# A change to a kernel

A Trainium2 kernel in Tile for eight cores. Each change is traced through the code before it is run; then its result is given, and at the end why.

## The inputs

From the reference program:

~~~python
kernel_name = 'mk_flamingo_gated_d1_seqx_r4_7ec5dc'
~~~

The reference program's inputs, by name, type and shape, before any split over the cores:

~~~text
x: bfloat16 [32, 112, 256]
ctx_512: bfloat16 [32, 375, 128]
g_xattn: bfloat16 [1]
g_ffn: bfloat16 [1]
L0_xattn_Wq: bfloat16 [256, 256]
L0_xattn_bq: bfloat16 [256]
L0_xattn_Wk: bfloat16 [128, 256]
L0_xattn_bk: bfloat16 [256]
L0_xattn_Wv: bfloat16 [128, 256]
L0_xattn_bv: bfloat16 [256]
L0_xattn_Wo: bfloat16 [256, 256]
L0_xattn_bo: bfloat16 [256]
L0_ffn_Wg: bfloat16 [256, 8]
L0_ffn_W1: bfloat16 [8, 256, 1024]
L0_ffn_b1: bfloat16 [8, 1024]
L0_ffn_W2: bfloat16 [8, 1024, 256]
L0_ffn_b2: bfloat16 [8, 256]
~~~

## The kernel

This version passes the check below.

~~~python
import numpy as np
import ml_dtypes
import concourse.bass as bass
from concourse import mybir
dt = mybir.dt
AF = mybir.ActivationFunctionType
ALU = mybir.AluOpType
AX = mybir.AxisListType
BF, F32 = dt.bfloat16, dt.float32
ALL = ("core_a", "core_b", "hbm")
NB, LQ, LK, DM, DI, NH, DK = 4, 112, 375, 256, 128, 16, 16
KC = 125
NTOK, CAP, FF = 3584, 896, 1024
ROUNDS = 5
BIG = 8192.0
def input_shard_spec():
    return {
        "x": (ALL, None, None),
        "ctx_512": (ALL, None, None),
        "L0_ffn_W1": (ALL, None, None),
        "L0_ffn_b1": (ALL, None),
        "L0_ffn_W2": (ALL, None, None),
        "L0_ffn_b2": (ALL, None),
    }
def _tables():
    p = np.arange(128)
    bf = np.zeros((128, 704), np.float32)
    bf[:, 0:128] = np.eye(128)
    bf[:, 128:256] = np.arange(128)[None, :]
    bf[:, 256:384] = 1.0
    lt = (p[:, None] % 16 == 0) & (p[:, None] // 16 < p[None, :] // 16)
    bf[:, 384:512] = lt
    rowid = np.zeros((128, 32), np.int64)
    for b in range(4):
        for r in range(8):
            rowid[:, b * 8 + r] = r * 448 + np.minimum(p, 111) * 4 + b
    bf[:, 512:544] = rowid // 64
    bf[:, 544:576] = rowid % 64
    bf[:, 576:592] = (p[:, None] % 16) == np.arange(16)[None, :]
    bf[:, 592:599] = np.arange(7)[None, :]
    f = np.zeros((128, 160), np.float32)
    f[:, 0:128] = np.eye(128)
    f[:, 128] = (p // 16) % 2 == 0
    f[:, 129] = (p // 16) % 2 == 1
    f[:, 130] = 224.0 * (p // 16) + BIG - 1.0
    for k in range(ROUNDS):
        f[:, 132 + k] = 2.0 / 17.0 ** (k + 1)
        f[:, 140 + k] = (p % 16 + 1) * 2.0 / 17.0 ** (k + 1)
    return bf.astype(ml_dtypes.bfloat16), f
def kernel(tc, ins, outs):
    nc = tc.nc
    v, a, g, t, sp = nc.vector, nc.scalar, nc.gpsimd, nc.tensor, nc.sync
    tb_np, tf_np = _tables()
    tb_d = nc.inline_tensor(tb_np, name="tabb")
    tf_d = nc.inline_tensor(tf_np, name="tabf")
    Hall = nc.dram_tensor("h_all", [NTOK, DM], BF)
    Dd = nc.dram_tensor("d_own", [NTOK, DM], BF)
    Hv = Hall[:, :].rearrange("(r p b) f -> r p b f", r=8, p=LQ)
    Dv = Dd[:, :].rearrange("(s p b) f -> s p b f", s=8, p=LQ)
    RG = [list(range(8))]
    with tc.sbuf_pool(name="sb", bufs=1) as sb, tc.psum_pool(name="ps", bufs=1) as ps:
        def S(shape, dtype, name, bufs=1):
            return sb.tile(shape, dtype, name=name, tag=name, bufs=bufs)
        def W(shape, dtype, name):
            return ps.tile(shape, dtype, name=name, tag="w", bufs=4)
        x_sb = S([LQ, NB, DM], BF, "x_sb")
        ctx = S([KC, 12, DI], BF, "ctx")
        wk = S([128, DM], BF, "wk")
        wv = S([128, DM], BF, "wv")
        wq = S([128, 2, DM], BF, "wq")
        wo = S([128, 2, DM], BF, "wo")
        tb = S([128, 704], BF, "tb")
        tf = S([128, 160], F32, "tf")
        wg = S([128, 2, 8], BF, "wg")
        bqc = S([128, 2], BF, "bqc")
        bkc = S([128, 2], BF, "bkc")
        bvc = S([128, 2], BF, "bvc")
        bor = S([1, DM], BF, "bor")
        gg = S([128, 2], BF, "gg")
        w1 = S([128, 2, FF], BF, "w1")
        w2 = S([128, 8, DM], BF, "w2")
        b1c = S([128, 8], BF, "b1c")
        b2r = S([1, DM], BF, "b2r")
        ctx_v = ins["ctx_512"][:, :, :].rearrange("b (c p) d -> p (b c) d", p=KC)
        sp.dma_start(ctx[:, 0:3, :], ctx_v[:, 0:3, :])
        a.dma_start(x_sb[:], ins["x"][:, :, :].rearrange("b p d -> p b d"))
        sp.dma_start(tb[:], tb_d[:, :])
        a.dma_start(wk[:], ins["L0_xattn_Wk"][:, :])
        a.dma_start(wq[:], ins["L0_xattn_Wq"][:, :].rearrange("(c p) n -> p c n", p=128))
        sp.dma_start(ctx[:, 3:12, :], ctx_v[:, 3:12, :])
        sp.dma_start(tf[:], tf_d[:, :])
        sp.dma_start(wv[:], ins["L0_xattn_Wv"][:, :])
        sp.dma_start(bkc[:], ins["L0_xattn_bk"][:].rearrange("(c p) -> p c", p=128))
        sp.dma_start(bqc[:], ins["L0_xattn_bq"][:].rearrange("(c p) -> p c", p=128))
        g.dma_start(gg[:, 0:1], ins["g_xattn"][:].rearrange("(o n) -> o n", o=1).broadcast_to([128, 1]))
        g.dma_start(gg[:, 1:2], ins["g_ffn"][:].rearrange("(o n) -> o n", o=1).broadcast_to([128, 1]))
        sp.dma_start(bvc[:], ins["L0_xattn_bv"][:].rearrange("(c p) -> p c", p=128))
        sp.dma_start(wo[:], ins["L0_xattn_Wo"][:, :].rearrange("(c p) n -> p c n", p=128))
        sp.dma_start(bor[:], ins["L0_xattn_bo"][:].rearrange("(o n) -> o n", o=1))
        sp.dma_start(wg[:], ins["L0_ffn_Wg"][:, :].rearrange("(c p) n -> p c n", p=128))
        sp.dma_start(w1[:], ins["L0_ffn_W1"][0, :, :].rearrange("(c p) n -> p c n", p=128))
        sp.dma_start(w2[:], ins["L0_ffn_W2"][0, :, :].rearrange("(c p) n -> p c n", p=128))
        sp.dma_start(b1c[:], ins["L0_ffn_b1"][0, :].rearrange("(c p) -> p c", p=128))
        sp.dma_start(b2r[:], ins["L0_ffn_b2"][:, :])
        ident, iota128 = tb[:, 0:128], tb[:, 128:256]
        onesm, ltri = tb[:, 256:384], tb[:, 384:512]
        thi, tlo = tb[:, 512:544], tb[:, 544:576]
        maskj, iota7 = tb[:, 576:592], tb[:, 592:599]
        identf = tf[:, 0:128]
        pid = v.partition_id()
        vpad = S([KC, 12, NH, 32], BF, "vpad")
        zt = S([128, 1792], BF, "zt")
        g.memset(vpad[:], 0.0)
        g.memset(vpad[:, :, :, DK : DK + 1], 1.0)
        g.memset(zt[:], 0.0)
        for i in range(4):
            sp.dma_start(Dd[896 * i : 896 * (i + 1), :].rearrange("(p r) f -> p (r f)", p=128), zt[:])
        a.preload_act_table_set("natural_log_exp_and_others")
        fin = S([LQ, NB, 8, DM], BF, "fin")
        L = S([128, NB, LQ], F32, "L")
        Lr = S([128, NB * LQ], F32, "Lr")
        Rcv = S([LQ, NB, 8, DM], BF, "Rcv")
        cm = tc.collective(replica_groups=RG, shared_outs=[Hall[:, :], Lr[:], Rcv[:], fin[:]], sems=13)
        with cm as cc:
            s_h, s_l, s_d, s_f = cc.sems[0:4], cc.sems[4], cc.sems[5:9], cc.sems[9:13]
            bq2 = S([128, 2], F32, "bq2")
            bk2 = S([128, 2], F32, "bk2")
            b12 = S([128, 8], F32, "b12")
            tg = S([128, 2], F32, "tg")
            v.tensor_copy(bq2[:], bqc[:])
            v.tensor_copy(bk2[:], bkc[:])
            v.tensor_copy(b12[:], b1c[:])
            v.tensor_scalar(tg[:], gg[:], 2.0, 60.0, ALU.mult, ALU.min)
            a.activation(tg[:], tg[:], AF.Exp)
            v.tensor_scalar(tg[:], tg[:], 1.0, None, ALU.add)
            v.reciprocal(tg[:], tg[:])
            v.tensor_scalar(tg[:], tg[:], -2.0, 1.0, ALU.mult, ALU.add)
            def layernorm(src, dst, nm):
                st = S([LQ, 6], F32, nm + "st", 2)
                mv = S([LQ, 2], F32, nm + "mv", 2)
                rs = S([LQ, 1], F32, nm + "rs", 2)
                v.bn_stats(st[:], src)
                v.bn_aggr(mv[:], st[:])
                v.tensor_scalar(rs[:], mv[:, 1:2], 1e-5, None, ALU.add)
                a.activation(rs[:], rs[:], AF.Ln)
                a.activation(rs[:], rs[:], AF.Exp, scale=-0.5)
                v.tensor_scalar(dst, src, mv[:, 0:1], rs[:], ALU.subtract, ALU.mult)
            xnT = S([128, 2, NB, LQ], BF, "xnT")
            for b in range(NB):
                xn = S([LQ, DM], BF, "xn", 2)
                layernorm(x_sb[:, b, :], xn[:], "l1")
                pt = W([128, 2, LQ], BF, "ptx")
                for c in range(2):
                    t.transpose(pt[:, c, :], xn[:, 128 * c : 128 * c + 128], ident[:LQ, :LQ])
                v.tensor_copy(xnT[:, :, b, :], pt[:])
            qp = S([128, 2, 2, NB, LQ], BF, "qp")
            for hh in range(2):
                pq = W([128, NB * LQ], F32, "pq")
                for c in range(2):
                    t.matmul(pq[:], wq[:, c, 128 * hh : 128 * hh + 128], xnT[:, c].rearrange("p b i -> p (b i)"), start=c == 0, stop=c == 1)
                for par in range(2):
                    v.tensor_scalar(qp[:, hh, par].rearrange("p b i -> p (b i)"), pq[:], bq2[:, hh : hh + 1], tf[:, 128 + par : 129 + par], ALU.add, ALU.mult)
            ctxT = S([128, 12, KC], BF, "ctxT")
            kT = S([128, 2, 12, KC], BF, "kT")
            def load_ctx(b):
                pt = W([128, 3, 128], BF, "ptc")
                for c in range(3):
                    t.transpose(pt[:, c, :KC], ctx[:, 3 * b + c, :], ident[:KC, :KC])
                v.tensor_copy(ctxT[:, 3 * b : 3 * b + 3, :], pt[:, :, :KC])
                for hh in range(2):
                    pk = W([128, 3 * KC], F32, "pk")
                    t.matmul(pk[:], wk[:, 128 * hh : 128 * hh + 128], ctxT[:, 3 * b : 3 * b + 3, :].rearrange("p c k -> p (c k)"), start=True, stop=True)
                    v.tensor_scalar(kT[:, hh, 3 * b : 3 * b + 3, :].rearrange("p c k -> p (c k)"), pk[:], bk2[:, hh : hh + 1], None, ALU.add)
            def load_v(b):
                for c in range(3):
                    pv = W([KC, DM], F32, "pv")
                    t.matmul(pv[:], ctxT[:, 3 * b + c, :], wv[:], start=True, stop=True)
                    v.tensor_copy(vpad[:, 3 * b + c, :, 0:DK], pv[:].rearrange("p (h d) -> p h d", h=NH))
            x1 = S([LQ, NB, DM], F32, "x1")
            hrow = S([LQ, NB, DM], BF, "hrow")
            hT = S([128, 2, NB, LQ], BF, "hT")
            bo2 = S([1, DM], BF, "bo2")
            ones1 = onesm[0:1, 0:128]
            wgr = S([128, 2, 8, 16], BF, "wgr")
            def scores(b, pT):
                for c in range(3):
                    for u in range(2):
                        st = ps.tile([KC, 2, 512], F32, name="st", tag="st", bufs=2)
                        for hh in range(2):
                            for j in range(2):
                                r0 = 32 * (2 * u + j)
                                t.matmul(
                                    st[:, j, 224 * hh : 224 * hh + 224].rearrange("p (a i) -> p a i", a=2),
                                    kT[r0 : r0 + 32, hh, 3 * b + c, :],
                                    qp[r0 : r0 + 32, hh, :, b, :],
                                    start=True,
                                    stop=True,
                                    tile_position=(r0, 0),
                                )
                        a.activation(pT[:, c, u].rearrange("p j x -> p j x"), st[:, :, 0:448], AF.Exp, scale=0.25)
            def finish(b, pT):
                po = W([128, 4, LQ], F32, "po")
                for G in range(4):
                    for c in range(3):
                        for j in range(4):
                            h = 4 * G + j
                            hh, pr, par = h // 8, (h % 8) // 2, h % 2
                            u, jj = pr // 2, pr % 2
                            off = 224 * hh + 112 * par
                            t.matmul(
                                po[32 * j : 32 * j + 32, G, :],
                                vpad[:, 3 * b + c, h, :],
                                pT[:, c, u, jj, off : off + 112],
                                start=c == 0,
                                stop=c == 2,
                                tile_position=(0, 32 * j),
                            )
                oT = S([128, 4, LQ], BF, "oT", 2)
                v.tensor_copy(oT[:], po[:])
                pn = W([LQ, 4, 4, 32], BF, "pn")
                for G in range(4):
                    t.transpose(pn[:, G].rearrange("p j d -> p (j d)"), oT[:, G, :], ident)
                rc = S([LQ, 16], F32, "rc", 2)
                pn2 = pn[:].rearrange("p g j d -> p (g j) d")
                v.reciprocal(rc[:], pn2[:, :, DK])
                at = S([LQ, NH, DK], BF, "at", 2)
                v.tensor_tensor(at[:], pn2[:, :, 0:DK], rc[:].unsqueeze(2).broadcast_to([LQ, NH, DK]), ALU.mult)
                pa = W([128, 2, LQ], BF, "pa")
                for c in range(2):
                    t.transpose(pa[:, c, :], at[:].rearrange("p h d -> p (h d)")[:, 128 * c : 128 * c + 128], ident[:LQ, :LQ])
                aT = S([128, 2, LQ], BF, "aT", 2)
                v.tensor_copy(aT[:], pa[:])
                py = W([LQ, DM], F32, "py")
                for c in range(2):
                    t.matmul(py[:], aT[:, c, :], wo[:, c, :], start=c == 0, stop=False)
                t.matmul(py[:], ones1[:, :LQ], bo2[:], start=False, stop=True)
                v.scalar_tensor_tensor(x1[:, b, :], py[:], tg[:LQ, 0:1], x_sb[:, b, :], ALU.mult, ALU.add)
                layernorm(x1[:, b, :], hrow[:, b, :], "l2")
                i0 = cc.remote_dma_broadcast_einops(Hv[:, :, b], hrow[:, b], remote_sem=s_h[b], repeat="R p f -> S R p f", exact_deps=True)
                cc.wait_inc(s_h[b], i0, acquire=[Hall[:, :]])
                ph = W([128, 2, LQ], BF, "ph")
                for c in range(2):
                    t.transpose(ph[:, c, :], hrow[:, b, 128 * c : 128 * c + 128], ident[:LQ, :LQ])
                v.tensor_copy(hT[:, :, b, :], ph[:])
                pl = W([128, LQ], F32, "pl")
                for c in range(2):
                    t.matmul(pl[:], wgr[:, c].rearrange("p e j -> p (e j)"), hT[:, c, b, :], start=c == 0, stop=c == 1)
                v.tensor_copy(L[:, b, :], pl[:])
            load_ctx(0)
            pTs = [S([KC, 3, 2, 2, 448], BF, "pT", 2) for _ in range(1)]
            scores(0, pTs[0])
            load_v(0)
            load_ctx(1)
            pb = W([1, DM], F32, "pb")
            for c in range(2):
                t.matmul(pb[:], bvc[:, c : c + 1], wo[:, c, :], start=c == 0, stop=c == 1)
            v.tensor_tensor(bo2[:], pb[:], bor[:], ALU.add)
            v.tensor_copy(wgr[:], wg[:].unsqueeze(3).broadcast_to([128, 2, 8, 16]))
            wgc = S([128, 2, 1], BF, "wgc")
            v.tensor_copy(wgc[:], wg[:, :, bass.ds(pid, 1)])
            wg2 = S([128, 2], F32, "wg2")
            v.tensor_tensor(wg2[:], wgc[:].rearrange("p c o -> p (c o)"), wgc[:].rearrange("p c o -> p (c o)"), ALU.mult)
            wgs = S([128, 1], BF, "wgs")
            v.tensor_tensor(wgs[:], wg2[:, 0:1], wg2[:, 1:2], ALU.add)
            pw = W([128, 1], F32, "pw")
            t.matmul(pw[:], onesm, wgs[:], start=True, stop=True)
            rr = S([128, 1], F32, "rr")
            v.tensor_scalar(rr[:], pw[:], 1e-20, None, ALU.add)
            a.activation(rr[:], rr[:], AF.Ln)
            a.activation(rr[:], rr[:], AF.Exp, scale=0.5)
            v.tensor_scalar(rr[:], rr[:], 16.3, None, ALU.mult)
            lo = S([128, 1], F32, "lo")
            v.tensor_scalar(lo[:], rr[:], -1.0, None, ALU.mult)
            stp = S([128, ROUNDS], F32, "stp")
            jst = S([128, ROUNDS], F32, "jst")
            v.tensor_scalar(stp[:], tf[:, 132 : 132 + ROUNDS], rr[:], None, ALU.mult)
            v.tensor_scalar(jst[:], tf[:, 140 : 140 + ROUNDS], rr[:], None, ALU.mult)
            for b in range(NB):
                if b + 1 < NB:
                    nxt = S([KC, 3, 2, 2, 448], BF, "pT", 2)
                    pTs.append(nxt)
                    scores(b + 1, nxt)
                finish(b, pTs[b])
                if b + 1 < NB:
                    load_v(b + 1)
                if b + 2 < NB:
                    load_ctx(b + 2)
            il = cc.remote_dma_broadcast_einops(Lr[:], L[:].rearrange("p b i -> p (b i)"), remote_sem=s_l, rearrange="R (S p) f -> S (R p) f")
            cc.wait_inc(s_l, il, acquire=[Lr[:]])
            a.preload_act_table(AF.Gelu)
            junk = S([128, 448], BF, "junk")
            j16 = S([128, 16], BF, "j16")
            for k in range(ROUNDS):
                thr = S([128, 1], F32, "thr", 2)
                cnt = S([128, 1], F32, "cnt", 2)
                cmj = S([128, 16], BF, "cmj", 2)
                m = S([128, 1], F32, "m", 2)
                v.tensor_tensor(thr[:], lo[:], jst[:, k : k + 1], ALU.add)
                v.tensor_scalar(junk[:], Lr[:], thr[:], -224.0, ALU.is_ge, ALU.add, accum_out=cnt[:])
                v.tensor_scalar(cmj[:], maskj, cnt[:], None, ALU.mult)
                pc = W([128, 16], F32, "pc")
                t.matmul(pc[:], onesm, cmj[:], start=True, stop=True)
                v.tensor_scalar(j16[:], pc[:], -896.0, 0.0, ALU.is_ge, ALU.add, accum_out=m[:])
                lo2 = S([128, 1], F32, "lo2", 2)
                v.scalar_tensor_tensor(lo2[:], m[:], stp[:, k : k + 1], lo[:], ALU.mult, ALU.add)
                lo = lo2
            mask = S([128, 448], F32, "mask")
            cnt = S([128, 1], F32, "cnt", 2)
            v.tensor_scalar(mask[:], Lr[:], lo[:], -224.0, ALU.is_ge, ALU.add, accum_out=cnt[:])
            cb = S([128, 1], BF, "cb")
            v.tensor_copy(cb[:], cnt[:])
            po_ = W([128, 1], F32, "po_")
            t.matmul(po_[:], ltri, cb[:], start=True, stop=True)
            off = S([128, 1], F32, "off")
            v.tensor_tensor(off[:], po_[:], tf[:, 130:131], ALU.add)
            onesf = S([128, 448], BF, "onesf")
            g.memset(onesf[:], 1.0)
            cs = S([128, 448], F32, "cs")
            v.tensor_tensor_scan(cs[:], onesf[:], mask[:], off[:], ALU.mult, ALU.add)
            pos = S([128, NB, LQ], F32, "pos")
            v.scalar_tensor_tensor(pos[:].rearrange("p b i -> p (b i)"), mask[:], -BIG, cs[:], ALU.mult, ALU.add)
            pp = W([LQ, NB, 8, 16], F32, "pp")
            for b in range(NB):
                t.transpose(pp[:, b].rearrange("p r j -> p (r j)"), pos[:, b, :], identf)
            posi = S([LQ, 32], dt.int32, "posi")
            v.tensor_copy(posi[:].rearrange("p (b r) -> p b r", b=NB), pp[:, :, :, 0])
            hii = S([LQ, 32], dt.int32, "hii")
            loi = S([LQ, 32], dt.int32, "loi")
            v.tensor_scalar(hii[:], posi[:], 7, None, ALU.logical_shift_right)
            v.tensor_scalar(loi[:], posi[:], 127, None, ALU.bitwise_and)
            hif = S([LQ, 32], BF, "hif")
            lof = S([LQ, 32], F32, "lof")
            v.tensor_copy(hif[:], hii[:])
            v.tensor_copy(lof[:], loi[:])
            bm = S([LQ, 32, 7], BF, "bm")
            v.tensor_tensor(bm[:], hif[:].unsqueeze(2).broadcast_to([LQ, 32, 7]), iota7[:LQ].unsqueeze(1).broadcast_to([LQ, 32, 7]), ALU.is_equal)
            b14 = S([LQ, 32, 2, 7], BF, "b14")
            v.tensor_tensor(b14[:, :, 0, :], bm[:], thi[:LQ].unsqueeze(2).broadcast_to([LQ, 32, 7]), ALU.mult)
            v.tensor_tensor(b14[:, :, 1, :], bm[:], tlo[:LQ].unsqueeze(2).broadcast_to([LQ, 32, 7]), ALU.mult)
            pi = W([128, 2, 7], F32, "pi")
            for c in range(32):
                ac = S([LQ, 128], BF, "ac", 8)
                v.tensor_scalar(ac[:], iota128[:LQ], lof[:, c : c + 1], None, ALU.is_equal)
                t.matmul(pi[:].rearrange("p a k -> p (a k)"), ac[:], b14[:, c].rearrange("p a k -> p (a k)"), start=c == 0, stop=c == 31)
            il_ = S([128, 7], F32, "il_")
            v.tensor_copy(il_[:], pi[:, 1, :])
            idx = S([128, 7], dt.uint32, "idx")
            v.scalar_tensor_tensor(idx[:], pi[:, 0, :], 64.0, il_[:], ALU.mult, ALU.add)
            yg = S([128, 7, DM], BF, "yg")
            for k in range(7):
                g.indirect_dma_start(yg[:, k, :], None, Hall[:, :], bass.IndirectOffsetOnAxis(ap=idx[:, k : k + 1], axis=0))
            xT = S([128, 2, CAP], BF, "xT")
            gt = S([128, 7], F32, "gt")
            groups = [(0, 2), (2, 4), (4, 7)]
            scat = []
            for k0, k1 in groups:
                N = 128 * (k1 - k0)
                pg = W([128, 4], F32, "pg")
                for k in range(k0, k1):
                    pt = W([128, 2, 128], BF, "ptg")
                    for c in range(2):
                        t.transpose(pt[:, c, :], yg[:, k, 128 * c : 128 * c + 128], ident)
                    v.tensor_copy(xT[:, :, 128 * k : 128 * k + 128], pt[:])
                    for c in range(2):
                        t.matmul(pg[:, k - k0 : k - k0 + 1], xT[:, c, 128 * k : 128 * k + 128], wgc[:, c, :], start=c == 0, stop=c == 1)
                hid = S([128, 8, 384], BF, "hid", 2)
                for f2 in range(4):
                    pf = ps.tile([128, 2, 512], F32, name="pf", tag="st", bufs=2)
                    for ff in range(2):
                        f = 2 * f2 + ff
                        for c in range(2):
                            t.matmul(pf[:, ff, 0:N], w1[:, c, 128 * f : 128 * f + 128], xT[:, c, 128 * k0 : 128 * k1], start=c == 0, stop=c == 1)
                        a.activation(hid[:, f, 0:N], pf[:, ff, 0:N], AF.Gelu, bias=b12[:, f : f + 1])
                a.activation(gt[:, k0:k1], pg[:, 0 : k1 - k0], AF.Tanh, scale=0.5)
                v.tensor_scalar(gt[:, k0:k1], gt[:, k0:k1], 0.5, 0.5, ALU.mult, ALU.add)
                v.tensor_scalar(gt[:, k0:k1], gt[:, k0:k1], tg[:, 1:2], None, ALU.mult)
                for k in range(k0, k1):
                    py = W([128, DM], F32, "py2")
                    for f in range(8):
                        t.matmul(py[:], hid[:, f, 128 * (k - k0) : 128 * (k - k0) + 128], w2[:, f, :], start=f == 0, stop=False)
                    t.matmul(py[:], ones1, b2r[:], start=False, stop=True)
                    ys = S([128, DM], BF, "ys", 4)
                    v.tensor_scalar(ys[:], py[:], gt[:, k : k + 1], None, ALU.mult)
                    sc = g.indirect_dma_start(Dd[:, :], bass.IndirectOffsetOnAxis(ap=idx[:, k : k + 1], axis=0), ys[:], None)
                    for o in scat:
                        tc.declare_no_dep(sc.ins, o.ins, reason="scatter rows are disjoint")
                    scat.append(sc)
            for b in range(NB):
                i3 = cc.remote_dma_broadcast_einops(Rcv[:, b], Dv[:, :, b], remote_sem=s_d[b], rearrange="R S p f -> S p R f")
                cc.wait_inc(s_d[b], i3, acquire=[Rcv[:, b]])
            res = S([LQ, NB, DM], BF, "res")
            for b in range(NB):
                pr = W([LQ, DM], F32, "pr")
                for r in range(8):
                    t.matmul(pr[:], ident[:LQ, :LQ], Rcv[:, b, r, :], start=r == 0, stop=r == 7)
                v.tensor_tensor(res[:, b, :], pr[:], x1[:, b, :], ALU.add)
                i5 = cc.remote_dma_broadcast_einops(fin[:, b], res[:, b], remote_sem=s_f[b], repeat="R p f -> S p R f")
                cc.wait_inc(s_f[b], i5, acquire=[fin[:, b]])
                ov = outs[0][:, :, :].rearrange("(r b) p f -> p b r f", r=8)
                sp.dma_start(ov[:, b], fin[:, b])
~~~

## The check

Each version is built for the chip and then run in the instruction-level simulator with its race detector on. The run must end, and the outputs must be finite and agree with the reference within bounds. A version can fail by a data race, a semaphore race, a deadlock, NaN or inf, wrong values, a read of memory that it has not written, or a refusal by the build. The simulator fills memory that was never written with NaN and refuses most reads of bytes that still belong to an earlier tile. Tile gives a tile its slot at its first write; tiles of one tag take their slots in the order in which the code first writes them, while other ready work may be reordered; a deadlock over slots is found when the kernel is built.

## Change 1, to the kernel above

~~~diff
--- before.py
+++ after.py
@@ -62,7 +62,9 @@
         def S(shape, dtype, name, bufs=1):
             return sb.tile(shape, dtype, name=name, tag=name, bufs=bufs)
         def W(shape, dtype, name):
-            return ps.tile(shape, dtype, name=name, tag="w", bufs=4)
+            return ps.tile(shape, dtype, name=name, tag="w", bufs=2)
+        def W2(shape, dtype, name):
+            return ps.tile(shape, dtype, name=name, tag="po", bufs=2)
         x_sb = S([LQ, NB, DM], BF, "x_sb")
         ctx = S([KC, 12, DI], BF, "ctx")
         wk = S([128, DM], BF, "wk")
@@ -73,7 +75,6 @@
         tf = S([128, 160], F32, "tf")
         wg = S([128, 2, 8], BF, "wg")
         bqc = S([128, 2], BF, "bqc")
-        bkc = S([128, 2], BF, "bkc")
         bvc = S([128, 2], BF, "bvc")
         bor = S([1, DM], BF, "bor")
         gg = S([128, 2], BF, "gg")
@@ -81,142 +82,152 @@
         w2 = S([128, 8, DM], BF, "w2")
         b1c = S([128, 8], BF, "b1c")
         b2r = S([1, DM], BF, "b2r")
+        zt = S([128, 1792], BF, "zt")
+        vpad = S([KC, 12, NH, 32], BF, "vpad")
+        half = S([LQ, 1], F32, "half")
+        eps = S([LQ, 1], F32, "eps")
         ctx_v = ins["ctx_512"][:, :, :].rearrange("b (c p) d -> p (b c) d", p=KC)
-        sp.dma_start(ctx[:, 0:3, :], ctx_v[:, 0:3, :])
-        a.dma_start(x_sb[:], ins["x"][:, :, :].rearrange("b p d -> p b d"))
-        sp.dma_start(tb[:], tb_d[:, :])
+        x_v = ins["x"][:, :, :].rearrange("b p d -> p b d")
+        sp.dma_start(x_sb[:, 0:1, :], x_v[:, 0:1, :])
+        a.dma_start(ctx[:, 0:3, :], ctx_v[:, 0:3, :])
+        sp.dma_start(tb[:, 0:128], tb_d[:, 0:128])
         a.dma_start(wk[:], ins["L0_xattn_Wk"][:, :])
-        a.dma_start(wq[:], ins["L0_xattn_Wq"][:, :].rearrange("(c p) n -> p c n", p=128))
+        sp.dma_start(wq[:], ins["L0_xattn_Wq"][:, :].rearrange("(c p) n -> p c n", p=128))
+        g.dma_start(bqc[:], ins["L0_xattn_bq"][:].rearrange("(c p) -> p c", p=128))
+        sp.dma_start(tf[:], tf_d[:, :])
+        sp.dma_start(x_sb[:, 1:4, :], x_v[:, 1:4, :])
         sp.dma_start(ctx[:, 3:12, :], ctx_v[:, 3:12, :])
-        sp.dma_start(tf[:], tf_d[:, :])
         sp.dma_start(wv[:], ins["L0_xattn_Wv"][:, :])
-        sp.dma_start(bkc[:], ins["L0_xattn_bk"][:].rearrange("(c p) -> p c", p=128))
-        sp.dma_start(bqc[:], ins["L0_xattn_bq"][:].rearrange("(c p) -> p c", p=128))
-        g.dma_start(gg[:, 0:1], ins["g_xattn"][:].rearrange("(o n) -> o n", o=1).broadcast_to([128, 1]))
-        g.dma_start(gg[:, 1:2], ins["g_ffn"][:].rearrange("(o n) -> o n", o=1).broadcast_to([128, 1]))
         sp.dma_start(bvc[:], ins["L0_xattn_bv"][:].rearrange("(c p) -> p c", p=128))
         sp.dma_start(wo[:], ins["L0_xattn_Wo"][:, :].rearrange("(c p) n -> p c n", p=128))
         sp.dma_start(bor[:], ins["L0_xattn_bo"][:].rearrange("(o n) -> o n", o=1))
+        sp.dma_start(gg[:, 0:1], ins["g_xattn"][:].rearrange("(o n) -> o n", o=1).broadcast_to([128, 1]))
+        sp.dma_start(gg[:, 1:2], ins["g_ffn"][:].rearrange("(o n) -> o n", o=1).broadcast_to([128, 1]))
+        sp.dma_start(tb[:, 128:704], tb_d[:, 128:704])
         sp.dma_start(wg[:], ins["L0_ffn_Wg"][:, :].rearrange("(c p) n -> p c n", p=128))
-        sp.dma_start(w1[:], ins["L0_ffn_W1"][0, :, :].rearrange("(c p) n -> p c n", p=128))
-        sp.dma_start(w2[:], ins["L0_ffn_W2"][0, :, :].rearrange("(c p) n -> p c n", p=128))
-        sp.dma_start(b1c[:], ins["L0_ffn_b1"][0, :].rearrange("(c p) -> p c", p=128))
-        sp.dma_start(b2r[:], ins["L0_ffn_b2"][:, :])
         ident, iota128 = tb[:, 0:128], tb[:, 128:256]
         onesm, ltri = tb[:, 256:384], tb[:, 384:512]
         thi, tlo = tb[:, 512:544], tb[:, 544:576]
         maskj, iota7 = tb[:, 576:592], tb[:, 592:599]
         identf = tf[:, 0:128]
-        pid = v.partition_id()
-        vpad = S([KC, 12, NH, 32], BF, "vpad")
-        zt = S([128, 1792], BF, "zt")
-        g.memset(vpad[:], 0.0)
-        g.memset(vpad[:, :, :, DK : DK + 1], 1.0)
-        g.memset(zt[:], 0.0)
-        for i in range(4):
-            sp.dma_start(Dd[896 * i : 896 * (i + 1), :].rearrange("(p r) f -> p (r f)", p=128), zt[:])
-        a.preload_act_table_set("natural_log_exp_and_others")
         fin = S([LQ, NB, 8, DM], BF, "fin")
         L = S([128, NB, LQ], F32, "L")
         Lr = S([128, NB * LQ], F32, "Lr")
         Rcv = S([LQ, NB, 8, DM], BF, "Rcv")
+        a.preload_act_table(AF.Exp)
         cm = tc.collective(replica_groups=RG, shared_outs=[Hall[:, :], Lr[:], Rcv[:], fin[:]], sems=13)
         with cm as cc:
             s_h, s_l, s_d, s_f = cc.sems[0:4], cc.sems[4], cc.sems[5:9], cc.sems[9:13]
-            bq2 = S([128, 2], F32, "bq2")
-            bk2 = S([128, 2], F32, "bk2")
-            b12 = S([128, 8], F32, "b12")
-            tg = S([128, 2], F32, "tg")
-            v.tensor_copy(bq2[:], bqc[:])
-            v.tensor_copy(bk2[:], bkc[:])
-            v.tensor_copy(b12[:], b1c[:])
-            v.tensor_scalar(tg[:], gg[:], 2.0, 60.0, ALU.mult, ALU.min)
-            a.activation(tg[:], tg[:], AF.Exp)
-            v.tensor_scalar(tg[:], tg[:], 1.0, None, ALU.add)
-            v.reciprocal(tg[:], tg[:])
-            v.tensor_scalar(tg[:], tg[:], -2.0, 1.0, ALU.mult, ALU.add)
-            def layernorm(src, dst, nm):
-                st = S([LQ, 6], F32, nm + "st", 2)
-                mv = S([LQ, 2], F32, nm + "mv", 2)
-                rs = S([LQ, 1], F32, nm + "rs", 2)
-                v.bn_stats(st[:], src)
-                v.bn_aggr(mv[:], st[:])
-                v.tensor_scalar(rs[:], mv[:, 1:2], 1e-5, None, ALU.add)
-                a.activation(rs[:], rs[:], AF.Ln)
-                a.activation(rs[:], rs[:], AF.Exp, scale=-0.5)
-                v.tensor_scalar(dst, src, mv[:, 0:1], rs[:], ALU.subtract, ALU.mult)
+            xn = S([LQ, NB, DM], BF, "xn")
             xnT = S([128, 2, NB, LQ], BF, "xnT")
-            for b in range(NB):
-                xn = S([LQ, DM], BF, "xn", 2)
-                layernorm(x_sb[:, b, :], xn[:], "l1")
-                pt = W([128, 2, LQ], BF, "ptx")
-                for c in range(2):
-                    t.transpose(pt[:, c, :], xn[:, 128 * c : 128 * c + 128], ident[:LQ, :LQ])
-                v.tensor_copy(xnT[:, :, b, :], pt[:])
             qp = S([128, 2, 2, NB, LQ], BF, "qp")
-            for hh in range(2):
-                pq = W([128, NB * LQ], F32, "pq")
-                for c in range(2):
-                    t.matmul(pq[:], wq[:, c, 128 * hh : 128 * hh + 128], xnT[:, c].rearrange("p b i -> p (b i)"), start=c == 0, stop=c == 1)
-                for par in range(2):
-                    v.tensor_scalar(qp[:, hh, par].rearrange("p b i -> p (b i)"), pq[:], bq2[:, hh : hh + 1], tf[:, 128 + par : 129 + par], ALU.add, ALU.mult)
             ctxT = S([128, 12, KC], BF, "ctxT")
             kT = S([128, 2, 12, KC], BF, "kT")
-            def load_ctx(b):
-                pt = W([128, 3, 128], BF, "ptc")
-                for c in range(3):
-                    t.transpose(pt[:, c, :KC], ctx[:, 3 * b + c, :], ident[:KC, :KC])
-                v.tensor_copy(ctxT[:, 3 * b : 3 * b + 3, :], pt[:, :, :KC])
-                for hh in range(2):
-                    pk = W([128, 3 * KC], F32, "pk")
-                    t.matmul(pk[:], wk[:, 128 * hh : 128 * hh + 128], ctxT[:, 3 * b : 3 * b + 3, :].rearrange("p c k -> p (c k)"), start=True, stop=True)
-                    v.tensor_scalar(kT[:, hh, 3 * b : 3 * b + 3, :].rearrange("p c k -> p (c k)"), pk[:], bk2[:, hh : hh + 1], None, ALU.add)
-            def load_v(b):
-                for c in range(3):
-                    pv = W([KC, DM], F32, "pv")
-                    t.matmul(pv[:], ctxT[:, 3 * b + c, :], wv[:], start=True, stop=True)
-                    v.tensor_copy(vpad[:, 3 * b + c, :, 0:DK], pv[:].rearrange("p (h d) -> p h d", h=NH))
             x1 = S([LQ, NB, DM], F32, "x1")
             hrow = S([LQ, NB, DM], BF, "hrow")
             hT = S([128, 2, NB, LQ], BF, "hT")
             bo2 = S([1, DM], BF, "bo2")
             ones1 = onesm[0:1, 0:128]
             wgr = S([128, 2, 8, 16], BF, "wgr")
-            def scores(b, pT):
+            tg = S([128, 2], F32, "tg")
+            bqm = S([128, 2, 2], F32, "bqm")
+            b12 = S([128, 8], F32, "b12")
+            wgc = S([128, 2, 1], BF, "wgc")
+            rr = S([128, 1], F32, "rr")
+            lo = S([128, 1], F32, "lo")
+            stp = S([128, ROUNDS], F32, "stp")
+            jst = S([128, ROUNDS], F32, "jst")
+            def stats(src):
+                st = S([LQ, 6], F32, "lnst", 4)
+                mv = S([LQ, 2], F32, "lnmv", 4)
+                rs = S([LQ, 1], F32, "lnrs", 4)
+                v.bn_stats(st[:], src)
+                v.bn_aggr(mv[:], st[:])
+                g.scalar_tensor_tensor(rs[:], mv[:, 1:2], eps[:], half[:], ALU.add, ALU.pow)
+                return mv, rs
+            def lnapply(eng, src, dst, mr):
+                eng.tensor_scalar(dst, src, mr[0][:, 0:1], mr[1][:], ALU.subtract, ALU.mult)
+            def x_tr(b):
+                pt = W([128, 2, LQ], BF, "ptx")
+                for c in range(2):
+                    t.transpose(pt[:, c, :], xn[:, b, 128 * c : 128 * c + 128], ident[:LQ, :LQ])
+                v.tensor_copy(xnT[:, :, b, :], pt[:])
+            def q_proj(b0, b1, hh, engs):
+                n = (b1 - b0) * LQ
+                pq = W([128, n], F32, "pq")
+                for c in range(2):
+                    t.matmul(pq[:], wq[:, c, 128 * hh : 128 * hh + 128], xnT[:, c, b0:b1].rearrange("p b i -> p (b i)"), start=c == 0, stop=c == 1)
+                for par in range(2):
+                    dst = qp[:, hh, par, b0:b1].rearrange("p b i -> p (b i)")
+                    if engs[par] == "a":
+                        a.activation(dst, pq[:], AF.Identity, bias=bqm[:, hh, par : par + 1], scale=tf[:, 128 + par : 129 + par])
+                    else:
+                        v.tensor_scalar(dst, pq[:], tf[:, 128 + par : 129 + par], bqm[:, hh, par : par + 1], ALU.mult, ALU.add)
+            def ctx_tr(b, eng):
+                pt = W([128, 3, 128], BF, "ptc")
                 for c in range(3):
-                    for u in range(2):
-                        st = ps.tile([KC, 2, 512], F32, name="st", tag="st", bufs=2)
-                        for hh in range(2):
-                            for j in range(2):
-                                r0 = 32 * (2 * u + j)
-                                t.matmul(
-                                    st[:, j, 224 * hh : 224 * hh + 224].rearrange("p (a i) -> p a i", a=2),
-                                    kT[r0 : r0 + 32, hh, 3 * b + c, :],
-                                    qp[r0 : r0 + 32, hh, :, b, :],
-                                    start=True,
-                                    stop=True,
-                                    tile_position=(r0, 0),
-                                )
-                        a.activation(pT[:, c, u].rearrange("p j x -> p j x"), st[:, :, 0:448], AF.Exp, scale=0.25)
-            def finish(b, pT):
-                po = W([128, 4, LQ], F32, "po")
-                for G in range(4):
-                    for c in range(3):
-                        for j in range(4):
-                            h = 4 * G + j
-                            hh, pr, par = h // 8, (h % 8) // 2, h % 2
-                            u, jj = pr // 2, pr % 2
-                            off = 224 * hh + 112 * par
-                            t.matmul(
-                                po[32 * j : 32 * j + 32, G, :],
-                                vpad[:, 3 * b + c, h, :],
-                                pT[:, c, u, jj, off : off + 112],
-                                start=c == 0,
-                                stop=c == 2,
-                                tile_position=(0, 32 * j),
-                            )
+                    t.transpose(pt[:, c, :KC], ctx[:, 3 * b + c, :], ident[:KC, :KC])
+                if eng is a:
+                    a.activation(ctxT[:, 3 * b : 3 * b + 3, :], pt[:, :, :KC], AF.Copy)
+                else:
+                    v.tensor_copy(ctxT[:, 3 * b : 3 * b + 3, :], pt[:, :, :KC])
+            def k_proj(b, hh, eng):
+                pk = W([128, 3 * KC], F32, "pk")
+                t.matmul(pk[:], wk[:, 128 * hh : 128 * hh + 128], ctxT[:, 3 * b : 3 * b + 3, :].rearrange("p c k -> p (c k)"), start=True, stop=True)
+                dst = kT[:, hh, 3 * b : 3 * b + 3, :].rearrange("p c k -> p (c k)")
+                if eng is a:
+                    a.activation(dst, pk[:], AF.Copy)
+                else:
+                    v.tensor_copy(dst, pk[:])
+            def v_proj(b, c):
+                pv = W([KC, DM], F32, "pv")
+                t.matmul(pv[:], ctxT[:, 3 * b + c, :], wv[:], start=True, stop=True)
+                v.tensor_copy(vpad[:, 3 * b + c, :, 0:DK], pv[:].rearrange("p (h d) -> p h d", h=NH))
+            sts, pTs, pos_ = {}, {}, {}
+            def scores(s):
+                b, c, u = s // 6, s % 6 // 2, s % 2
+                st = ps.tile([KC, 2, 512], F32, name="st", tag="st", bufs=2)
+                sts[s] = st
+                for hh in range(2):
+                    for j in range(2):
+                        r0 = 32 * (2 * u + j)
+                        t.matmul(
+                            st[:, j, 224 * hh : 224 * hh + 224].rearrange("p (a i) -> p a i", a=2),
+                            kT[r0 : r0 + 32, hh, 3 * b + c, :],
+                            qp[r0 : r0 + 32, hh, :, b, :],
+                            start=True,
+                            stop=True,
+                            tile_position=(r0, 0),
+                        )
+            def expo(s):
+                pT = S([KC, 2, 448], BF, "pT", 4)
+                pTs[s] = pT
+                a.activation(pT[:], sts[s][:, :, 0:448], AF.Exp, scale=0.25)
+            def pv_mm(s):
+                b, c, u = s // 6, s % 6 // 2, s % 2
+                if s % 6 == 0:
+                    pos_[b] = W2([128, 4, LQ], F32, "po")
+                po = pos_[b]
+                for hh in range(2):
+                    G = 2 * hh + u
+                    for j in range(4):
+                        jj, par = j // 2, j % 2
+                        off = 224 * hh + 112 * par
+                        t.matmul(
+                            po[32 * j : 32 * j + 32, G, :],
+                            vpad[:, 3 * b + c, 4 * G + j, :],
+                            pTs[s][:, jj, off : off + 112],
+                            start=c == 0,
+                            stop=c == 2,
+                            tile_position=(0, 32 * j),
+                        )
+            fs = {}
+            def f_oT(b):
                 oT = S([128, 4, LQ], BF, "oT", 2)
-                v.tensor_copy(oT[:], po[:])
+                v.tensor_copy(oT[:], pos_[b][:])
+                fs[b, "oT"] = oT
+            def f_at(b):
+                oT = fs[b, "oT"]
                 pn = W([LQ, 4, 4, 32], BF, "pn")
                 for G in range(4):
                     t.transpose(pn[:, G].rearrange("p j d -> p (j d)"), oT[:, G, :], ident)
@@ -225,66 +236,126 @@
                 v.reciprocal(rc[:], pn2[:, :, DK])
                 at = S([LQ, NH, DK], BF, "at", 2)
                 v.tensor_tensor(at[:], pn2[:, :, 0:DK], rc[:].unsqueeze(2).broadcast_to([LQ, NH, DK]), ALU.mult)
+                fs[b, "at"] = at
+            def f_aT(b):
+                at = fs[b, "at"]
                 pa = W([128, 2, LQ], BF, "pa")
                 for c in range(2):
                     t.transpose(pa[:, c, :], at[:].rearrange("p h d -> p (h d)")[:, 128 * c : 128 * c + 128], ident[:LQ, :LQ])
                 aT = S([128, 2, LQ], BF, "aT", 2)
                 v.tensor_copy(aT[:], pa[:])
+                fs[b, "aT"] = aT
+            def f_x1(b):
+                aT = fs[b, "aT"]
                 py = W([LQ, DM], F32, "py")
                 for c in range(2):
                     t.matmul(py[:], aT[:, c, :], wo[:, c, :], start=c == 0, stop=False)
                 t.matmul(py[:], ones1[:, :LQ], bo2[:], start=False, stop=True)
                 v.scalar_tensor_tensor(x1[:, b, :], py[:], tg[:LQ, 0:1], x_sb[:, b, :], ALU.mult, ALU.add)
-                layernorm(x1[:, b, :], hrow[:, b, :], "l2")
-                i0 = cc.remote_dma_broadcast_einops(Hv[:, :, b], hrow[:, b], remote_sem=s_h[b], repeat="R p f -> S R p f", exact_deps=True)
-                cc.wait_inc(s_h[b], i0, acquire=[Hall[:, :]])
+                mr = stats(x1[:, b, :])
+                lnapply(v if b == NB - 1 else g, x1[:, b, :], hrow[:, b, :], mr)
+                i_h.append(cc.remote_dma_broadcast_einops(Hv[:, :, b], hrow[:, b], remote_sem=s_h[b], repeat="R p f -> S R p f", exact_deps=True))
+            i_h = []
+            def f_hT(b):
                 ph = W([128, 2, LQ], BF, "ph")
                 for c in range(2):
                     t.transpose(ph[:, c, :], hrow[:, b, 128 * c : 128 * c + 128], ident[:LQ, :LQ])
                 v.tensor_copy(hT[:, :, b, :], ph[:])
+            def f_L(b):
                 pl = W([128, LQ], F32, "pl")
                 for c in range(2):
                     t.matmul(pl[:], wgr[:, c].rearrange("p e j -> p (e j)"), hT[:, c, b, :], start=c == 0, stop=c == 1)
                 v.tensor_copy(L[:, b, :], pl[:])
-            load_ctx(0)
-            pTs = [S([KC, 3, 2, 2, 448], BF, "pT", 2) for _ in range(1)]
-            scores(0, pTs[0])
-            load_v(0)
-            load_ctx(1)
-            pb = W([1, DM], F32, "pb")
-            for c in range(2):
-                t.matmul(pb[:], bvc[:, c : c + 1], wo[:, c, :], start=c == 0, stop=c == 1)
-            v.tensor_tensor(bo2[:], pb[:], bor[:], ALU.add)
-            v.tensor_copy(wgr[:], wg[:].unsqueeze(3).broadcast_to([128, 2, 8, 16]))
-            wgc = S([128, 2, 1], BF, "wgc")
-            v.tensor_copy(wgc[:], wg[:, :, bass.ds(pid, 1)])
-            wg2 = S([128, 2], F32, "wg2")
-            v.tensor_tensor(wg2[:], wgc[:].rearrange("p c o -> p (c o)"), wgc[:].rearrange("p c o -> p (c o)"), ALU.mult)
-            wgs = S([128, 1], BF, "wgs")
-            v.tensor_tensor(wgs[:], wg2[:, 0:1], wg2[:, 1:2], ALU.add)
-            pw = W([128, 1], F32, "pw")
-            t.matmul(pw[:], onesm, wgs[:], start=True, stop=True)
-            rr = S([128, 1], F32, "rr")
-            v.tensor_scalar(rr[:], pw[:], 1e-20, None, ALU.add)
-            a.activation(rr[:], rr[:], AF.Ln)
-            a.activation(rr[:], rr[:], AF.Exp, scale=0.5)
-            v.tensor_scalar(rr[:], rr[:], 16.3, None, ALU.mult)
-            lo = S([128, 1], F32, "lo")
-            v.tensor_scalar(lo[:], rr[:], -1.0, None, ALU.mult)
-            stp = S([128, ROUNDS], F32, "stp")
-            jst = S([128, ROUNDS], F32, "jst")
-            v.tensor_scalar(stp[:], tf[:, 132 : 132 + ROUNDS], rr[:], None, ALU.mult)
-            v.tensor_scalar(jst[:], tf[:, 140 : 140 + ROUNDS], rr[:], None, ALU.mult)
+            def misc1():
+                v.tensor_scalar(tg[:], gg[:], 2.0, 60.0, ALU.mult, ALU.min)
+                a.activation(tg[:], tg[:], AF.Exp)
+                v.tensor_scalar(tg[:], tg[:], 1.0, None, ALU.add)
+                v.reciprocal(tg[:], tg[:])
+                v.tensor_scalar(tg[:], tg[:], -2.0, 1.0, ALU.mult, ALU.add)
+                pb = W([1, DM], F32, "pb")
+                for c in range(2):
+                    t.matmul(pb[:], bvc[:, c : c + 1], wo[:, c, :], start=c == 0, stop=c == 1)
+                v.tensor_tensor(bo2[:], pb[:], bor[:], ALU.add)
+                g.tensor_copy(wgr[:], wg[:].unsqueeze(3).broadcast_to([128, 2, 8, 16]))
+            def misc2():
+                pid = g.partition_id()
+                g.tensor_copy(wgc[:], wg[:, :, bass.ds(pid, 1)])
+                wg2 = S([128, 2], F32, "wg2")
+                g.tensor_tensor(wg2[:], wgc[:].rearrange("p c o -> p (c o)"), wgc[:].rearrange("p c o -> p (c o)"), ALU.mult)
+                wgs = S([128, 1], BF, "wgs")
+                g.tensor_tensor(wgs[:], wg2[:, 0:1], wg2[:, 1:2], ALU.add)
+                pw = W([128, 1], F32, "pw")
+                t.matmul(pw[:], onesm, wgs[:], start=True, stop=True)
+                v.tensor_scalar(rr[:], pw[:], 1e-20, 16.3 * 16.3, ALU.add, ALU.mult)
+                hp = S([128, 1], F32, "hp")
+                g.memset(hp[:], 0.5)
+                g.tensor_tensor(rr[:], rr[:], hp[:], ALU.pow)
+                g.tensor_scalar(lo[:], rr[:], -1.0, None, ALU.mult)
+                g.tensor_scalar(stp[:], tf[:, 132 : 132 + ROUNDS], rr[:], None, ALU.mult)
+                g.tensor_scalar(jst[:], tf[:, 140 : 140 + ROUNDS], rr[:], None, ALU.mult)
+                g.tensor_copy(b12[:], b1c[:])
+            ET = mybir.EngineType
+            with tc.manual_schedule(engines={ET.PE, ET.Activation, ET.DVE}):
+                g.memset(half[:], -0.5)
+                g.memset(eps[:], 1e-5)
+                v.memset(vpad[:], 0.0)
+                v.memset(vpad[:, :, :, DK : DK + 1], 1.0)
+                mr0 = stats(x_sb[:, 0, :])
+                g.tensor_tensor(bqm[:], bqc[:].unsqueeze(2).broadcast_to([128, 2, 2]), tf[:, 128:130].unsqueeze(1).broadcast_to([128, 2, 2]), ALU.mult)
+                ctx_tr(0, a)
+                k_proj(0, 0, a)
+                lnapply(v, x_sb[:, 0, :], xn[:, 0, :], mr0)
+                x_tr(0)
+                k_proj(0, 1, a)
+                q_proj(0, 1, 0, "va")
+                q_proj(0, 1, 1, "va")
+                scores(0)
+                mrs = [stats(x_sb[:, b, :]) for b in range(1, 4)]
+                for b in range(1, 4):
+                    lnapply(g, x_sb[:, b, :], xn[:, b, :], mrs[b - 1])
+                v_proj(0, 0)
+                g.memset(zt[:], 0.0)
+                F = [[] for _ in range(34)]
+                F[0] = [lambda: ctx_tr(1, v), lambda: v_proj(0, 1)]
+                F[1] = [lambda: k_proj(1, 0, v), lambda: k_proj(1, 1, v)]
+                F[2] = [lambda: x_tr(1), lambda: v_proj(0, 2), lambda: x_tr(2)]
+                F[3] = [lambda: x_tr(3), lambda: q_proj(1, 4, 0, "vv")]
+                F[4] = [lambda: q_proj(1, 4, 1, "vv")]
+                F[5] = [lambda: v_proj(1, 0), misc1, misc2]
+                for b in range(1, 5):
+                    s0 = 6 * b
+                    F[s0] += [lambda b=b: f_oT(b - 1)]
+                    F[s0 + 1] += [lambda b=b: f_at(b - 1)]
+                    F[s0 + 2] += [lambda b=b: f_aT(b - 1)]
+                    F[s0 + 3] += [lambda b=b: f_x1(b - 1)]
+                    F[s0 + 5] += [lambda b=b: f_hT(b - 1)]
+                    F[s0 + 6] += [lambda b=b: f_L(b - 1)]
+                    if b < 4:
+                        F[s0 + 1] += [lambda b=b: v_proj(b, 1)]
+                        F[s0 + 4] += [lambda b=b: v_proj(b, 2)]
+                    if b < 3:
+                        F[s0] += [lambda b=b: ctx_tr(b + 1, v)]
+                        F[s0 + 2] += [lambda b=b: k_proj(b + 1, 0, v)]
+                        F[s0 + 4] += [lambda b=b: k_proj(b + 1, 1, v)]
+                        F[s0 + 5] += [lambda b=b: v_proj(b + 1, 0)]
+                for s in range(34):
+                    if s < 24:
+                        expo(s)
+                    if s + 1 < 24:
+                        scores(s + 1)
+                    if 1 <= s <= 24:
+                        pv_mm(s - 1)
+                    for f in F[s]:
+                        f()
+                    if s == 3:
+                        for i in range(4):
+                            sp.dma_start(Dd[896 * i : 896 * (i + 1), :].rearrange("(p r) f -> p (r f)", p=128), zt[:])
+                        sp.dma_start(b1c[:], ins["L0_ffn_b1"][0, :].rearrange("(c p) -> p c", p=128))
+                        sp.dma_start(w1[:], ins["L0_ffn_W1"][0, :, :].rearrange("(c p) n -> p c n", p=128))
+                        sp.dma_start(w2[:], ins["L0_ffn_W2"][0, :, :].rearrange("(c p) n -> p c n", p=128))
+                        sp.dma_start(b2r[:], ins["L0_ffn_b2"][:, :])
             for b in range(NB):
-                if b + 1 < NB:
-                    nxt = S([KC, 3, 2, 2, 448], BF, "pT", 2)
-                    pTs.append(nxt)
-                    scores(b + 1, nxt)
-                finish(b, pTs[b])
-                if b + 1 < NB:
-                    load_v(b + 1)
-                if b + 2 < NB:
-                    load_ctx(b + 2)
+                cc.wait_inc(s_h[b], i_h[b], acquire=[Hall[:, :]])
             il = cc.remote_dma_broadcast_einops(Lr[:], L[:].rearrange("p b i -> p (b i)"), remote_sem=s_l, rearrange="R (S p) f -> S (R p) f")
             cc.wait_inc(s_l, il, acquire=[Lr[:]])
             a.preload_act_table(AF.Gelu)
@@ -337,7 +408,7 @@
             b14 = S([LQ, 32, 2, 7], BF, "b14")
             v.tensor_tensor(b14[:, :, 0, :], bm[:], thi[:LQ].unsqueeze(2).broadcast_to([LQ, 32, 7]), ALU.mult)
             v.tensor_tensor(b14[:, :, 1, :], bm[:], tlo[:LQ].unsqueeze(2).broadcast_to([LQ, 32, 7]), ALU.mult)
-            pi = W([128, 2, 7], F32, "pi")
+            pi = W2([128, 2, 7], F32, "pi")
             for c in range(32):
                 ac = S([LQ, 128], BF, "ac", 8)
                 v.tensor_scalar(ac[:], iota128[:LQ], lof[:, c : c + 1], None, ALU.is_equal)
@@ -355,7 +426,7 @@
             scat = []
             for k0, k1 in groups:
                 N = 128 * (k1 - k0)
-                pg = W([128, 4], F32, "pg")
+                pg = W2([128, 4], F32, "pg")
                 for k in range(k0, k1):
                     pt = W([128, 2, 128], BF, "ptg")
                     for c in range(2):
@@ -375,7 +446,7 @@
                 v.tensor_scalar(gt[:, k0:k1], gt[:, k0:k1], 0.5, 0.5, ALU.mult, ALU.add)
                 v.tensor_scalar(gt[:, k0:k1], gt[:, k0:k1], tg[:, 1:2], None, ALU.mult)
                 for k in range(k0, k1):
-                    py = W([128, DM], F32, "py2")
+                    py = W2([128, DM], F32, "py2")
                     for f in range(8):
                         t.matmul(py[:], hid[:, f, 128 * (k - k0) : 128 * (k - k0) + 128], w2[:, f, :], start=f == 0, stop=False)
                     t.matmul(py[:], ones1, b2r[:], start=False, stop=True)
~~~

### Trace

1. The diff in order.
   - Tag "w" falls from 4 to 2 PSUM buffers, and a new tag "po" gets 2.
   - `bkc` goes. `zt` and `vpad` move up, and `half` and `eps` are new.
   - The loads are reordered; `x_sb` and `tb` are loaded in pieces.
   - The prologue becomes small functions: `stats`, `lnapply`, `x_tr`, `q_proj`, `ctx_tr`, `k_proj`, `v_proj`, `scores`, `expo`, `pv_mm`, `f_*`, `misc1` and `misc2`.
   - `pT` becomes [KC,2,448] with 4 buffers.
   - A list `F` drives 34 trips under `manual_schedule`.
   - The `wait_inc` calls on `s_h` move behind the loop.
   - `pi`, `pg` and `py2` move to tag "po".

2. PSUM space. "w" takes 2 banks, "po" takes 2, and "st" has 2 buffers of [.,2,512] F32, which is 4 KiB or 2 banks each, so 4. The total is 8 banks of 8. `pq` with n = 336 F32 is 1344 B, and `po` is 4×112×4 = 1792 B; each lies in one bank. The space fits.

3. SBUF. `pT` shrinks from 2×10752 B to 4×1792 B per partition, while `xn` grows from 2×512 to 2048 B. The sum goes down.

4. Is the key bias needed? `k_proj` now copies `pk` without it. The missing term is q·bk, which is the same for every key of one query and head, so the softmax cancels it. `q_proj` computes `pq*mask + bqm` with `bqm = bq*mask`, equal to the old (q+bq)*mask. Both are equivalent algebraically.

5. The powers. `g.scalar_tensor_tensor(rs[:], mv[:, 1:2], eps[:], half[:], ALU.add, ALU.pow)` gives (var+1e-5)^-0.5, since `half` holds -0.5. `rr` is ((sum+1e-20)·16.3²)^0.5, which matches the old formula. The GpSimd operands here are SBUF tiles; `pw` is read by `v`. The Trainium skill does not say whether GpSimd takes pow, so nothing is concluded from it.

6. Producers before readers, first trips. `ctx_tr(0)`, `k_proj(0,·)`, `x_tr(0)` and `q_proj(0,1,·)` precede `scores(0)`. Trip s=0 runs `expo(0)`, `scores(1)`, `ctx_tr(1)`, `v_proj(0,1)`. Trip 1 runs `pv_mm(0)`, needing `vpad` chunk 0, written by `v_proj(0,0)` before the loop. `pv_mm(2)` at trip 3 needs chunk 1 from F[0]; `pv_mm(4)` at trip 5 needs chunk 2 from F[2]. `scores(6)` at trip 5 needs `kT` from F[1] and `qp` from F[3] and F[4]. All are earlier in the code.

7. Middle and last trips. `scores(12)` at trip 11 needs `k_proj(2,1)`, in F[10]. `pv_mm(12)` at trip 13 needs `v_proj(2,0)`, in F[11]. `f_oT(0)` in F[6] follows `pv_mm(5)`, the last write of po(0). `f_x1(0)` in F[9] follows `misc1` in F[5], which writes `tg` and `bo2`. `f_L(3)` is F[30], inside the 34. `b1c` is loaded at trip 3, and `misc2` copies it at trip 5.

8. Slots as a possible deadlock. `scores(s+1)` takes the st slot of s-1, whose `expo` was issued one trip earlier. `pT` has 4 slots and is consumed one trip after its write. Each function using "w" holds one tile and issues its evacuation before returning. po(2) reuses po(0), long since copied by `f_oT(0)`. In the FFN, `pg` is read by the Tanh before `py2` cycles the two "po" slots. No cycle shows.

9. Now the accumulation inside `po`. Does the new order still keep each sum? All four G lie in one bank:
   `po[32 * j : 32 * j + 32, G, :]` with `start=c == 0`, `stop=c == 2`.
   The old loop ran G outside and c inside, so group G finished all three c before group G+1 started. The new one has `b, c, u = s // 6, s % 6 // 2, s % 2`, then `G = 2 * hh + u`.
   - Trip s=0 (c=0, u=0) starts G=0 and then G=2 for each j.
   - Trip s=1 (c=0, u=1) starts G=1 and then G=3.
   - Trips 2 to 5 add c=1 and c=2 with start False.
   Thus four groups are open at once in the same bank × quadrant j, each opened with a start.

10. The PSUM page of the Trainium skill says that a starting matmul clears the written bits over the whole 2 KiB bank on the quadrants it writes, and that a later non-start matmul overwrites where the bit is clear, with no error. Followed for quadrant j:
    - G=0 starts, setting bits on columns 0–111.
    - G=2 starts, clearing the bank's bits and setting columns 224–335.
    - G=1 starts, clearing again and setting 112–223.
    - G=3 starts, clearing again and setting 336–447.
    After s=1 only G=3 holds set bits. The data of G=0, 1 and 2 is present, but its bits are clear.

11. Trip s=2 (c=1, u=0) writes G=0 and G=2 without start. The bits are clear, so both are overwritten, and the c=0 partial is lost. Trip s=3 overwrites G=1 but adds correctly into G=3. At c=2 all bits are set and all four add. The final `po` for G=0, 1 and 2 sums keys 125–374 only; heads 0–11 of 16 lose 125 of 375 keys.

12. Could the normalisation hide this? Column DK of `vpad` is 1.0, so the denominator loses the same keys: `v.reciprocal(rc[:], pn2[:, :, DK])` stays positive and finite. The result is an attention average over two thirds of the keys, which is a different vector from the full average. It enters `x1`, the layernormed `hrow`, the router logits `L`, and so the capacity selection too. For a non-zero gate `tg`, the error reaches the outputs both directly and by tokens changing expert membership. The drawn gate values are not printed.

13. The remaining `s_h` hunk. Each `wait_inc(s_h[b], i_h[b], ...)` still precedes the gathers from `Hall`; the index b pairs them as appended. `i_h` is bound before `f_x1` is called.

14. Weighing. The slots, banks, producers and waits close. The order of the starts in `pv_mm` does not: it drops the first key chunk for three of four groups in every batch, on any schedule, because PE issues these in the written order. No NaN arises and nothing unwritten is read. The forecast is finite wrong values; the chief doubt is whether the gate is small enough to bring the error inside the bounds.

Verdict before the run: it gives wrong values (chance of passing: 5 in 100).

### Result

The version was refused by the build.

~~~text
ValueError: I-175: Engine Pool is invalid for TensorScalarPtr instruction. Must be DVE. A scalar_tensor_tensor runs only on the Vector engine (DVE), and the compiler refuses the program. Use nc.vector.scalar_tensor_tensor
~~~

## Trying a fix

I-175 says that a scalar_tensor_tensor, built as a TensorScalarPtr instruction, runs only on the Vector engine and was placed on Pool. The line is `g.scalar_tensor_tensor(rs[:], mv[:, 1:2], eps[:], half[:], ALU.add, ALU.pow)`, which the change added in `stats`; every other scalar_tensor_tensor uses `v`. A repair that stays on Pool has to supply (var + eps)^-0.5 in forms that Pool takes. Two `g.tensor_tensor` calls over the same [LQ,1] tiles keep the work on Pool, as the change meant, and use the form that `misc2` has for `rr`. The second fault is that of steps 9 to 11: four starts share one bank and quadrant in `pv_mm`. One start and one stop per quadrant, at trips 0 and 5 of a batch, keep the new order.

~~~diff
--- before.py
+++ after.py
@@ -144,5 +144,6 @@
                 v.bn_stats(st[:], src)
                 v.bn_aggr(mv[:], st[:])
-                g.scalar_tensor_tensor(rs[:], mv[:, 1:2], eps[:], half[:], ALU.add, ALU.pow)
+                g.tensor_tensor(rs[:], mv[:, 1:2], eps[:], ALU.add)
+                g.tensor_tensor(rs[:], rs[:], half[:], ALU.pow)
                 return mv, rs
             def lnapply(eng, src, dst, mr):
@@ -218,6 +219,6 @@
                             vpad[:, 3 * b + c, 4 * G + j, :],
                             pTs[s][:, jj, off : off + 112],
-                            start=c == 0,
-                            stop=c == 2,
+                            start=s % 6 == 0 and hh == 0,
+                            stop=s % 6 == 5 and hh == 1,
                             tile_position=(0, 32 * j),
                         )
~~~

No scalar_tensor_tensor is left on Pool, and both new operations use existing tiles, so no space is added. In each quadrant the start for G=0 clears the bank's bits; G=2, 1 and 3 then overwrite at their first write, and all four add for the later chunks. The remaining risk is Pool's acceptance of pow or of tensor_scalar with pointer scalars, a check on accumulation groups, or an ordering fault that the refusal hid. A pass is somewhat likelier than not. Chance of passing: 66 in 100.

The patched version passed the check.

The run confirms that Pool takes both `tensor_tensor` calls, and that the version with both hunks passes; it was not run on a chip. The patch cures the refusal and gives up only the fused form, for one more Pool instruction. No run tested the `pv_mm` hunk alone, so its need rests on the PSUM rule. "at trips 0 and 5 of a batch": those are values of `s % 6`; the loop calls `pv_mm(s - 1)`, one trip later.

## Why change 1 failed

The rule that decides the case is the builder's own, given in its message: a `scalar_tensor_tensor` runs only on the Vector engine. The message names the instruction form and no ALU operation. `ALU.pow` stays on `g` in the patched version, and so does `lnapply` with two pointer scalars. Before the change, the layernorm used `v.tensor_scalar` and two activations instead.

The second fault has the rule of step 10. Before the change, each group finished its three chunks before the next start in its quadrant.

On a chip. The build refuses this version, so no program exists and nothing reaches a chip.

The trace in hindsight. Step 5 quoted the refused line and missed the refusal. It checked the memories and the arithmetic, asked only whether GpSimd takes `pow`, and closed with nothing concluded. Whether GpSimd has the instruction at all was not asked. The kernel and the diff together showed a reason to ask: all other `scalar_tensor_tensor` calls are on `v`, and this one is new on `g`. That contrast raises the suspicion; the rule is the builder's.

Step 14 ranked a numerical fault first, though a build refusal precedes any value.

Steps 9 to 12 found a second fault by the PSUM page's rule. No version with that fault alone was run, so its wrong values are not shown. The recounted figures hold: heads 0–11 would lose 125 of 375 keys. The patched version does not have it, since only G=0 starts in each quadrant.

To carry over. When a change moves an operation to another engine, check that the builder accepts that instruction form there; this is a question separate from its ALU op and its operand memories. A `scalar_tensor_tensor` must stay on `nc.vector`, even where `tensor_tensor` with `pow` builds on `nc.gpsimd`.
